# A change to a kernel

A Trainium2 kernel in Tile for eight cores. Each change is traced through the code before it is run; then its result is given, and at the end why.

## The inputs

From the reference program:

~~~python
kernel_name = 'mk_adaln_d1_jaxref_r8_7c9596'
~~~

The reference program's inputs, by name, type and shape, before any split over the cores:

~~~text
L0_attn_x: bfloat16 [4, 1024, 128]
L0_attn_W_q: bfloat16 [128, 128]
L0_attn_W_k: bfloat16 [128, 128]
L0_attn_W_v: bfloat16 [128, 128]
L0_attn_W_o: bfloat16 [128, 128]
L0_attn_gn_weight: bfloat16 [128]
L0_attn_gn_bias: bfloat16 [128]
L0_ffn_router_w: bfloat16 [8, 128]
L0_ffn_router_b: bfloat16 [8]
L0_ffn_w1: bfloat16 [8, 512, 128]
L0_ffn_b1: bfloat16 [8, 512]
L0_ffn_w2: bfloat16 [8, 128, 512]
L0_ffn_b2: bfloat16 [8, 128]
L0_ffn_ln_w: bfloat16 [128]
L0_ffn_ln_b: bfloat16 [128]
L0_c: bfloat16 [4, 128]
L0_wmod: bfloat16 [128, 768]
~~~

## The kernel

This version passes the check below.

~~~python
import numpy as np
import ml_dtypes
import concourse.bass as bass
import concourse.tile as tile
from concourse import mybir
BF = mybir.dt.bfloat16
F32 = mybir.dt.float32
U32 = mybir.dt.uint32
ALU = mybir.AluOpType
ACT = mybir.ActivationFunctionType
ENG = mybir.EngineType
RG = [list(range(8))]
AX = ("core_a", "core_b", "hbm")
NH, DH, T = 16, 8, 512
def input_shard_spec():
    return {
        "L0_attn_x": (("core_a", "core_b"), "hbm", None),
        "L0_c": (("core_a", "core_b"), None),
        "L0_ffn_w1": (AX, None, None),
        "L0_ffn_w2": (AX, None, None),
    }
def _consts():
    gam = 1.0 - 2.0 ** (-5.0 - np.arange(NH, dtype=np.float64))
    gch = np.repeat(gam, DH)
    p = np.arange(128)
    i = np.arange(T)
    ident = np.eye(128)
    qtab = gch[:, None] ** i[None, :] / np.sqrt(DH)
    tok = (np.arange(4) * 128)[None, :, None] + p[:, None, None]
    vtab = gch[None, None, :] ** (-tok)
    mask = ((p % 64)[:, None] <= np.arange(64)[None, :]).astype(float)
    bd = (p[:, None] // 8 == p[None, :] // 8).astype(float)
    hm = ((p // 8) % 4)[:, None] == np.arange(4)[None, :]
    iota8 = np.broadcast_to(np.arange(8.0), (128, 8))
    zf = np.eye(128)
    zf[0, :] = -1.0
    zf[:, 0] = 0.0
    sel = np.zeros((128, 8, 128))
    sel[np.arange(8), np.arange(8), 0] = 1.0
    ca = np.concatenate([ident, mask, bd, iota8], 1).astype(ml_dtypes.bfloat16)
    cb = np.concatenate([qtab, vtab.reshape(128, 512)], 1).astype(ml_dtypes.bfloat16)
    bdg = bd * (gch**T)[:, None]
    cf = np.concatenate([bd / 8192.0, bdg, hm.astype(float)], 1).astype(np.float32)
    cc = np.concatenate([zf, sel.reshape(128, 1024)], 1).astype(ml_dtypes.bfloat16)
    return ca, cb, cf, cc
def kernel(tc: tile.TileContext, ins: dict, outs: list) -> None:
    with tc.manual_schedule(
        engines={ENG.PE, ENG.DVE, ENG.Activation, ENG.Pool, ENG.SP}
    ):
        _body(tc, ins, outs)
def _body(tc, ins, outs):
    from contextlib import ExitStack
    nc = tc.nc
    x = ins["L0_attn_x"]
    out = outs[0]
    tabs = _consts()
    ca_d, cb_d, cf_d, cz_d = (
        nc.inline_tensor(t, name=f"tabs_{i}") for i, t in enumerate(tabs)
    )
    V, S_, PE, G = nc.vector, nc.scalar, nc.tensor, nc.gpsimd
    XAX = mybir.AxisListType.X
    with ExitStack() as es:
        pool = es.enter_context(tc.sbuf_pool(name="sb", bufs=1))
        work = es.enter_context(tc.sbuf_pool(name="wk", bufs=4))
        ps = es.enter_context(tc.psum_pool(name="ps", bufs=1))
        def sb(shape, dt, name):
            return pool.tile(shape, dt, name=name)
        def bank(b, shape, dt, name):
            return ps.tile(shape, dt, name=name, tag=f"bank{b}", bufs=1)
        w_mine = sb([128, 2, 512], BF, "w_mine")
        w1_all = sb([128, 8, 512], BF, "w1_all")
        w2_all = sb([128, 8, 512], BF, "w2_all")
        sx_mine = sb([128, 8], F32, "sx_mine")
        sx_all = sb([128, 18, 8], F32, "sx_all")
        st_mine = sb([128, 2, 4], F32, "st_mine")
        st_all = sb([128, 8, 8], F32, "st_all")
        o_mine = sb([128, 4, 128], BF, "o_mine")
        o_lo = sb([128, 8, 256], BF, "o_lo")
        o_hi = [sb([64, 8, 256], BF, f"o_hi{j}") for j in range(2)]
        o_all = [o_lo[:], o_hi[0][:], o_hi[1][:]]
        x_own = sb([128, 4, 128], BF, "x_own")
        w1n = sb([128, 4, 128], BF, "w1n")
        w2n = sb([128, 512], BF, "w2n")
        wn = sb([128, 4, 128], BF, "wn")
        cat = sb([128, 328], BF, "cat")
        cbt = sb([128, 1024], BF, "cbt")
        czt = sb([128, 1152], BF, "czt")
        cft = sb([128, 260], F32, "cft")
        rwn = sb([8, 128], BF, "rwn")
        c_col = sb([128, 1], BF, "c_col")
        gn_col = sb([128, 2], BF, "gn_col")
        wmod = sb([128, 768], BF, "wmod")
        b1n = sb([128, 512], BF, "b1n")
        b2x = sb([128, 4, 128], BF, "b2x")
        cwb = sb([128, 128], BF, "cwb")
        rb = sb([1, 8], BF, "rb")
        lnw = sb([128, 128], BF, "lnw")
        lnb = sb([128, 128], BF, "lnb")
        vz = sb([128, 4, 4, 128], BF, "vz")
        eps5 = sb([128, 1], F32, "eps5")
        eps12 = sb([128, 1], F32, "eps12")
        mhalf = sb([128, 2], F32, "mhalf")
        xn2 = sb([128, 4, 128], BF, "xn2")
        sink = sb([128, 1], F32, "sink")
        def col(ap):
            return ap.rearrange("o c -> c o")
        vpid = V.partition_id()
        vbase = V.snap(vpid & 6)
        cc = es.enter_context(
            tc.collective(
                replica_groups=RG,
                shared_outs=[
                    w1_all[:], w2_all[:], sx_all[:, 0:8, :], st_all[:],
                    o_lo[:], o_hi[0][:], o_hi[1][:],
                ],
                sems=7,
            )
        )
        es.enter_context(nc.allow_non_contiguous_dma(reason="columns of 128"))
        sync = nc.sync
        sync.dma_start(
            out=x_own[:, 0:2], in_=x[0, 0:256].rearrange("(p n) c -> p n c", n=2)
        )
        sync.dma_start(
            out=x_own[:, 2:4], in_=x[0, 256:512].rearrange("(n p) c -> p n c", p=128)
        )
        G.dma_start(out=cat[:], in_=ca_d[:, :])
        sync.dma_start(out=c_col[:], in_=col(ins["L0_c"][:, :]))
        sync.dma_start(out=wmod[:], in_=ins["L0_wmod"][:, :])
        sync.dma_start(out=wn[:, 2, :], in_=ins["L0_attn_W_v"][:, :])
        sync.dma_start(out=wn[:, 1, :], in_=ins["L0_attn_W_k"][:, :])
        sync.dma_start(out=wn[:, 0, :], in_=ins["L0_attn_W_q"][:, :])
        sync.dma_start(
            out=w1n[:], in_=ins["L0_ffn_w1"][0].rearrange("(p f) h -> p f h", f=4)
        )
        G.dma_start(out=w2n[:], in_=ins["L0_ffn_w2"][0])
        th = sb([128, 1], F32, "th")
        ebase = sb([128, 1], F32, "ebase")
        V.memset(ebase[:], float(np.exp(-1.0)))
        G.tensor_tensor(th[:], ebase[:], c_col[:], ALU.pow)
        G.memset(vz[:, 2:4], 0.0)
        sync.dma_start(out=wn[:, 3, :], in_=ins["L0_attn_W_o"][:, :])
        sync.dma_start(out=rwn[:], in_=ins["L0_ffn_router_w"][:, :])
        G.dma_start(out=gn_col[:, 0:1], in_=col(ins["L0_attn_gn_weight"][None, :]))
        G.dma_start(out=gn_col[:, 1:2], in_=col(ins["L0_attn_gn_bias"][None, :]))
        G.memset(b1n[:], 0.0)
        G.memset(b2x[:], 0.0)
        sync.dma_start(out=cbt[:], in_=cb_d[:, :])
        sync.dma_start(out=cft[:], in_=cf_d[:, :])
        sync.dma_start(out=czt[:], in_=cz_d[:, :])
        sync.dma_start(out=b1n[0:8, :], in_=ins["L0_ffn_b1"][:, :])
        sync.dma_start(
            out=lnw[:], in_=ins["L0_ffn_ln_w"][None, :].broadcast_to([128, 128])
        )
        sync.dma_start(
            out=lnb[:], in_=ins["L0_ffn_ln_b"][None, :].broadcast_to([128, 128])
        )
        for n in range(4):
            sync.dma_start(out=b2x[8 * n : 8 * n + 8, n, :], in_=ins["L0_ffn_b2"][:, :])
        sync.dma_start(out=rb[:], in_=ins["L0_ffn_router_b"][None, :])
        gpid = G.partition_id()
        pslot = G.snap((gpid & 6) + 9 - (gpid & 1) * 9)
        ident, mask = cat[:, 0:128], cat[:, 128:192]
        bd, iota8 = cat[:, 192:320], cat[:, 320:328]
        qtab, vtab = cbt[:, 0:512], cbt[:, 512:1024]
        gavg, bdg, hm = cft[:, 0:128], cft[:, 128:256], cft[:, 256:260]
        zf = czt[:, 0:128]
        def sel(e, k=8):
            return czt[0:k, 128 + 128 * e : 256 + 128 * e]
        wz = sb([128, 512], BF, "wz")
        V.memset(wz[:], 0.0)
        V.memset(eps5[:], 1e-5)
        V.memset(sink[:], 0.0)
        V.memset(sx_all[:, 8:18, :], 0.0)
        V.memset(eps12[:], 1e-12)
        V.memset(mhalf[:], -0.5)
        V.memset(xn2[:, :, 0:1], 1.0)
        V.memset(vz[:, 0:2], 0.0)
        ones = sb([128, 128], BF, "ones")
        def fill(b, count):
            u = bank(b, [128, 512], F32, "fill")
            for _ in range(count):
                PE.matmul(u[:], lhsT=wz[:, 0:128], rhs=wz[:], start=True, stop=True)
        fill(6, 6)
        scf = sb([128, 1], F32, "scf")
        sc = sb([128, 2], BF, "sc")
        st1 = sb([128, 4, 6], F32, "st1")
        mv1 = sb([128, 4, 2], F32, "mv1")
        rs1 = sb([128, 4], F32, "rs1")
        sh1 = sb([128, 1], F32, "sh1")
        S_.activation(sink[:], sink[:], ACT.Sqrt)
        for n in range(4):
            V.bn_stats(st1[:, n, :], x_own[:, n, :])
        for n in range(4):
            V.bn_aggr(mv1[:, n, :], st1[:, n, :])
        S_.activation(rs1[:], mv1[:, :, 1], ACT.Sqrt, bias=eps5[:])
        V.tensor_scalar(th[:], th[:], 1.0, None, ALU.add)
        V.reciprocal(th[:], th[:])
        V.tensor_tensor(scf[:], th[:], c_col[:], ALU.mult)
        V.reciprocal(rs1[:], rs1[:])
        V.tensor_copy(sc[:, 0:1], scf[:])
        mod_ps = bank(1, [128, 6], F32, "mod_ps")
        modc = sb([128, 6], F32, "modc")
        sa, ca1, sbm, cb1 = (modc[:, k : k + 1] for k in range(4))
        wt_ps = bank(0, [128, 384], BF, "wt_ps")
        w1_ps = bank(2, [128, 512], BF, "w1_ps")
        wT = sb([128, 384], BF, "wT")
        def mod_col(n, k):
            plus = n in (1, 3)
            for j in range(2):
                PE.matmul(
                    mod_ps[:, n : n + 1], lhsT=wmod[:, k * 128 : (k + 1) * 128],
                    rhs=sc[:, j : j + 1], start=(j == 0), stop=(j == 1 and not plus),
                )
            if plus:
                PE.matmul(
                    mod_ps[:, n : n + 1], lhsT=ident, rhs=xn2[:, 0, 0:1],
                    start=False, stop=True,
                )
        owr = sb([128, 136], BF, "owr")
        xn = sb([128, 4, 128], BF, "xn")
        hT = sb([128, 512], BF, "hT")
        hTv = [
            hT[:, 0:256].rearrange("c (p n) -> c n p", n=2),
            hT[:, 256:512].rearrange("c (n p) -> c n p", p=128),
        ]
        xt = [bank(4 + h, [128, 2, 128], BF, f"xt{h}") for h in range(2)]
        V.scalar_tensor_tensor(
            sh1[:], mv1[:, 3, 0:1], -1.0, rs1[:, 3:4], ALU.mult, ALU.mult
        )
        for n in range(4):
            if n < 3:
                V.tensor_scalar(
                    xn[:, n, :], x_own[:, n, :], mv1[:, n, 0:1], rs1[:, n : n + 1],
                    ALU.subtract, ALU.mult,
                )
            else:
                S_.activation(
                    xn[:, n, :], x_own[:, n, :], ACT.Identity, bias=sh1[:],
                    scale=rs1[:, n : n + 1],
                )
            if n == 0:
                V.tensor_tensor(sc[:, 1:2], scf[:], sc[:, 0:1], ALU.subtract)
                for m, k in enumerate((0, 1, 3, 4, 2, 5)):
                    mod_col(m, k)
            PE.transpose(xt[n // 2][:, n % 2, :], xn[:, n, :], ident)
            if n == 1:
                for k in (2, 1, 0):
                    PE.transpose(wt_ps[:, k * 128 : (k + 1) * 128], wn[:, k, :], ident)
            if n == 2:
                V.tensor_copy(modc[:], mod_ps[:])
        S_.activation(hTv[0], xt[0][:], ACT.Identity, bias=sa, scale=ca1)
        S_.copy(wT[:], wt_ps[:])
        V.tensor_scalar(hTv[1], xt[1][:], ca1, sa, ALU.mult, ALU.add)
        for f in range(4):
            PE.transpose(w1_ps[:, f * 128 : (f + 1) * 128], w1n[:, f, :], ident)
        S_.copy(w_mine[:, 0, :], w1_ps[:])
        gc = sb([128, 2], F32, "gc")
        gt1 = sb([128, 2], F32, "gt1")
        gbs = sb([128, 2], BF, "gbs")
        gbd = sb([128, 2, 128], BF, "gbd")
        gb = sb([128, 128], F32, "gb")
        wog = sb([128, 128], F32, "wog")
        gnf = sb([128, 2], F32, "gnf")
        gnb_rep = sb([128, 128], BF, "gnb_rep")
        wo = owr[:, 0:128]
        g = modc[:, 4:6]
        G.tensor_scalar(gc[:], g, -0.25, None, ALU.min)
        G.tensor_scalar(gt1[:], g, 0.25, -0.25, ALU.max, ALU.add)
        G.tensor_tensor(gc[:], gc[:], gt1[:], ALU.add)
        G.tensor_scalar(gt1[:], g, 0.0, 0.5, ALU.is_ge, ALU.mult)
        G.tensor_tensor(gc[:], gc[:], gt1[:], ALU.add)
        G.tensor_scalar(wn[:, 3, :], wn[:, 3, :], gc[:, 0:1], None, ALU.mult)
        inc_w1 = cc.remote_dma_broadcast_einops(
            w1_all[:], w_mine[:, 0, :], remote_sem=cc.sems[0], repeat="R p f -> S p R f"
        )
        G.memset(ones[:], 1.0)
        G.tensor_copy(gbs[:, 0:1], gc[:, 1:2])
        G.tensor_tensor(gbs[:, 1:2], gc[:, 1:2], gbs[:, 0:1], ALU.subtract)
        G.tensor_tensor(
            gbd[:], ident[:, None, :].to_broadcast([128, 2, 128]),
            gbs[:, :, None].to_broadcast([128, 2, 128]), ALU.mult,
        )
        G.memset(cwb[:], 0.0)
        q_ps = bank(0, [128, 512], F32, "q_ps")
        kT_ps = bank(4, [128, 512], F32, "kT_ps")
        v_ps = bank(6, [128, 4, 128], F32, "v_ps")
        k_ps = bank(7, [128, 4, 128], F32, "k_ps")
        PE.matmul(q_ps[:], lhsT=wT[:, 0:128], rhs=hT[:], start=True, stop=True)
        PE.matmul(kT_ps[:], lhsT=wT[:, 128:256], rhs=hT[:], start=True, stop=True)
        for dst, o in ((v_ps, 256), (k_ps, 128)):
            for t in range(4):
                PE.matmul(
                    dst[:, t, :], lhsT=hT[:, t * 128 : (t + 1) * 128],
                    rhs=wT[:, o : o + 128], start=True, stop=True,
                )
        o_ps = bank(3, [128, 136], BF, "o_ps")
        PE.transpose(o_ps[:, 0:128], wn[:, 3, :], ident)
        PE.transpose(o_ps[:, 128:136], rwn[:], ident[0:8, 0:8])
        w2_ps = bank(0, [128, 512], BF, "w2_ps")
        for f in range(4):
            PE.transpose(w2_ps[:, f * 128 : (f + 1) * 128], w2n[:, f::4], ident)
        fill(2, 2)
        gb_ps = bank(3, [128, 128], F32, "gb_ps")
        for j in range(2):
            PE.matmul(
                gb_ps[:], lhsT=ones[:], rhs=gbd[:, j, :], start=(j == 0), stop=(j == 1)
            )
        fill(2, 1)
        qT = sb([128, 512], BF, "qT")
        kT = sb([128, 512], BF, "kT")
        ktok = sb([128, 4, 128], BF, "ktok")
        qm = sb([128, 8, 4, 64], BF, "qm")
        qTv = qT[:].rearrange("p (c i) -> p c i", i=64)
        S_.copy(kT[:], kT_ps[:])
        S_.copy(owr[:], o_ps[:])
        V.tensor_tensor(qT[:], q_ps[:], qtab, ALU.mult)
        S_.mul(qm[:, :, 3, :], qTv, hm[:, 3:4])
        for m in range(3):
            V.tensor_scalar(qm[:, :, m, :], qTv, hm[:, m : m + 1], None, ALU.mult)
        S_.copy(ktok[:], k_ps[:])
        S_.copy(gb[:], gb_ps[:])
        S_.copy(w_mine[:, 1, :], w2_ps[:])
        def vz_view(t, p0, p1, order):
            zv = vz[p0:p1, t, :, :].rearrange("p m f -> p (m f)")
            mr = [[136, 4], [32, 4]] if order == "mr" else [[32, 4], [136, 4]]
            return bass.AP(
                tensor=zv.tensor, offset=zv.offset, ap=[list(zv.ap[0])] + mr + [[1, 8]]
            )
        for t in range(4):
            V.tensor_tensor(
                vz_view(t, 0, 128, "mr"),
                v_ps[:, t, :].rearrange("p (r m e) -> p m r e", r=4, m=4),
                vtab[:, t * 128 : (t + 1) * 128].rearrange(
                    "p (r m e) -> p m r e", r=4, m=4
                ),
                ALU.mult,
            )
        A = [sb([128, 4, 4, 64], BF, f"a{r}") for r in range(4)]
        Ar = sb([128, 8, 512], BF, "Ar")
        sc_ps = {}
        def scores(tp, r, b):
            sp = bank(b, [128, 512], F32, f"sc{tp}{r}")
            sc_ps[tp, r] = sp
            return sp
        def score_mm(tp, rs):
            for w in range(2):
                for r in rs:
                    for s in range(2):
                        c = 4 * tp + 2 * w + s
                        PE.matmul(
                            sc_ps[tp, r][64 * s : 64 * s + 64, w * 256 : w * 256 + 256],
                            lhsT=kT[32 * r : 32 * r + 32, c * 64 : c * 64 + 64],
                            rhs=qm[32 * r : 32 * r + 32, c, :, :],
                            start=True, stop=True,
                        )
        def score_copy(tp, r):
            S_.copy(Ar[:, 4 * tp + r, :], sc_ps[tp, r][:])
        def score_mask(tp, r, direct=False, eng=V):
            src = sc_ps[tp, r][:] if direct else Ar[:, 4 * tp + r, :]
            eng.tensor_tensor(
                A[r][:, 2 * tp : 2 * tp + 2].rearrange("p w m i -> p (w m) i"),
                src.rearrange("p (w i) -> p w i", i=64),
                mask[:, None, :].to_broadcast([128, 8, 64]),
                ALU.mult,
            )
        S = sb([128, 8, 128], BF, "S")
        stm = sb([128, 128], F32, "stm")
        sts = [bank(6, [128, 4, 128], F32, "stA"), bank(7, [128, 4, 128], F32, "stB")]
        def st_mm(c, t, p1, start):
            PE.matmul(
                sts[c // 4][:, c % 4, :], lhsT=ktok[0:p1, t, :],
                rhs=vz_view(t, 0, p1, "rm"), start=start, stop=True,
                skip_group_check=True,
            )
        def states(c):
            for t in range(c // 2):
                st_mm(c, t, 128, c == 4 and t == 0)
            if c % 2:
                st_mm(c, c // 2, 64, False)
        bdc = bd[:, None, :]
        for r, b in zip(range(4), (2, 1, 5, 3)):
            scores(0, r, b)
        score_mm(0, (0, 1, 2, 3))
        scores(1, 0, 0)
        scores(1, 1, 4)
        score_mm(1, (0, 1))
        score_mask(0, 0, direct=True)
        for r in (1, 3):
            score_copy(0, r)
        M = sb([128, 128], BF, "M")
        S_.mul(M[:], zf, cb1)
        S_.copy(M[:, 0:1], sbm)
        score_mask(0, 1, eng=G)
        score_mask(0, 3, eng=G)
        for t in range(4):
            st_mm(0, t, 128, t == 0)
        for c in range(1, 4):
            states(c)
        score_mask(0, 2, direct=True)
        V.tensor_tensor(stm[:], sts[0][:, 0, :], bdg, ALU.mult)
        V.tensor_reduce(
            sx_mine[:], stm[:].rearrange("p (h e) -> p e h", e=8), XAX, ALU.add
        )
        inc_x = cc.remote_dma_broadcast_einops(
            sx_all[:, 0:8, :], sx_mine[:], remote_sem=cc.sems[1],
            repeat="R p f -> S p R f",
        )
        inc_w2 = cc.remote_dma_broadcast_einops(
            w2_all[:], w_mine[:, 1, :], remote_sem=cc.sems[2], repeat="R p f -> S p R f"
        )
        V.tensor_tensor(
            S[:, 1:4, :], sts[0][:, 1:4, :], bdc.to_broadcast([128, 3, 128]), ALU.mult
        )
        scores(1, 2, 2)
        scores(1, 3, 1)
        score_mm(1, (2, 3))
        for c in range(4, 8):
            states(c)
        for r in (3, 0, 1, 2):
            score_copy(1, r)
        score_mask(1, 0)
        V.tensor_tensor(
            S[:, 4:8, :], sts[1][:], bdc.to_broadcast([128, 4, 128]), ALU.mult
        )
        Sp = sb([128, 128], BF, "Sp")
        score_mask(1, 3, eng=G)
        cc.wait_inc(cc.sems[1], inc_x, acquire=[sx_all[:, 0:8, :]])
        G.tensor_tensor(
            Sp[:].rearrange("p (h e) -> p h e", e=8),
            bd.rearrange("p (h e) -> p h e", e=8),
            sx_all[:, bass.ds(pslot, 1), :].to_broadcast([128, 16, 8]),
            ALU.mult,
        )
        for r in (1, 2):
            score_mask(1, r)
        G.tensor_copy(gnf[:], gn_col[:])
        G.tensor_scalar(wog[:], wo, gnf[:, 0:1], None, ALU.mult)
        G.tensor_copy(gnb_rep[:], gn_col[:, 1:2].to_broadcast([128, 128]))
        wf = sb([128, 8, 512], BF, "wf")
        fb = {}
        def fold_mm(e, b):
            u = bank(b, [128, 512], F32, f"fold{e}")
            fb[e] = u
            PE.matmul(u[:], lhsT=M[:], rhs=w1_all[:, e, :], start=True, stop=False)
            PE.matmul(
                u[:].rearrange("p (f q) -> p f q", f=4), lhsT=sel(e, 128),
                rhs=b1n[:].rearrange("e (q f) -> e f q", f=4),
                start=False, stop=True,
            )
        def fold_out(e, copy=S_.copy):
            copy(wf[:, e, :], fb[e][:])
        y = {}
        def values(t):
            u = t % 2
            for s in range(2):
                c = 2 * t + s
                if c > 0:
                    PE.matmul(
                        y[t // 2, s][:, u, :], lhsT=S[:, c, :],
                        rhs=qT[:, c * 64 : c * 64 + 64],
                        start=(u == 0), stop=False, skip_group_check=True,
                    )
            for m in range(4):
                for s in range(2):
                    for r in range(4):
                        PE.matmul(
                            y[t // 2, s][32 * r : 32 * r + 32, u, :],
                            lhsT=vz[64 * s : 64 * s + 64, t, m, 32 * r : 32 * r + 32],
                            rhs=A[r][64 * s : 64 * s + 64, t, m, :],
                            start=(t == 0 and s == 0 and m == 0), stop=False,
                            skip_group_check=True,
                        )
        qv = qT[:].rearrange("p (a t s i) -> p a s t i", a=2, s=2, i=64)
        ysq = sb([128, 4, 128], BF, "ysq")
        yT = sb([128, 512], BF, "yT")
        yTv = yT[:].rearrange("p (a t s i) -> p a s t i", a=2, s=2, i=64)
        for a, bs in enumerate(((5, 3), (6, 7))):
            for s in range(2):
                y[a, s] = bank(bs[s], [128, 2, 64], F32, f"y{a}{s}")
            values(2 * a)
            values(2 * a + 1)
            if a == 0:
                cc.wait_inc(cc.sems[0], inc_w1, acquire=[w1_all[:]])
                fold_mm(0, 0)
                fold_out(0)
                fill(4, 1)
            for s in range(2):
                PE.matmul(
                    y[a, s][:], lhsT=Sp[:], rhs=qv[:, a, s], start=False, stop=True,
                    skip_group_check=True,
                )
            for s in range(2):
                k = 2 * a + s
                V.tensor_scalar(
                    yTv[:, a, s], y[a, s][:], 1.0, 0.0, ALU.mult, ALU.add,
                    accum_out=st_mine[:, 0, k : k + 1],
                )
                S_.activation(
                    ysq[:, 2 * a + 1 - s, :], y[a, 1 - s][:].rearrange("p t i -> p (t i)"),
                    ACT.Square, accum_out=st_mine[:, 1, 2 * a + 1 - s : 2 * a + 2 - s],
                )
        inc_s = cc.remote_dma_broadcast_einops(
            st_all[:], st_mine[:].rearrange("p k j -> p (k j)"), remote_sem=cc.sems[3], repeat="R p f -> S p R f"
        )
        lwg = sb([128, 128], F32, "lwg")
        lbg = sb([128, 128], F32, "lbg")
        fold_mm(1, 4)
        fold_mm(2, 2)
        fold_mm(3, 1)
        fold_out(1)
        fold_out(2)
        fold_out(3)
        G.tensor_tensor(lwg[:], lnw[:], gb[:], ALU.mult)
        G.tensor_tensor(lbg[:], lnb[:], gb[:], ALU.mult)
        x2 = [bank(6 + h, [128, 2, 128], F32, f"x2_{h}") for h in range(2)]
        def residual_mm(h):
            PE.matmul(
                x2[h][:], lhsT=ident, rhs=x_own[:, 2 * h : 2 * h + 2, :],
                start=True, stop=False, skip_group_check=True,
            )
            PE.matmul(
                x2[h][:], lhsT=gnb_rep[:], rhs=wo[:, None, :].to_broadcast([128, 2, 128]),
                start=False, stop=False, skip_group_check=True,
            )
        residual_mm(0)
        cc.wait_inc(cc.sems[3], inc_s, acquire=[st_all[:]])
        st_sum = sb([128, 8], F32, "st_sum")
        V.tensor_tensor(
            st_sum[:], st_all[:, bass.ds(vbase, 1), :].rearrange("p o f -> p (o f)"),
            st_all[:, bass.ds(vbase + 1, 1), :].rearrange("p o f -> p (o f)"), ALU.add,
        )
        gs = bank(5, [128, 2, 4], F32, "gs")
        PE.matmul(gs[:].rearrange("p k j -> p (k j)"), lhsT=gavg, rhs=st_sum[:], start=True, stop=True)
        nv = sb([128, 1], F32, "nv")
        rsg = sb([128, 1], F32, "rsg")
        gsc = sb([128, 2], F32, "gsc")
        gm = gsc[:, 0:1]
        V.tensor_reduce(gsc[:], gs[:], XAX, ALU.add)
        V.scalar_tensor_tensor(nv[:], gm, gm, gsc[:, 1:2], ALU.mult, ALU.subtract)
        S_.activation(rsg[:], nv[:], ACT.Sqrt, bias=eps5[:], scale=-1.0)
        ynT = sb([128, 512], BF, "ynT")
        wogr = sb([128, 128], BF, "wogr")
        for h in range(2):
            hs = slice(256 * h, 256 * h + 256)
            V.tensor_scalar(ynT[:, hs], yT[:, hs], gm, None, ALU.subtract)
        V.reciprocal(rsg[:], rsg[:])
        V.tensor_scalar(wogr[:], wog[:], rsg[:], None, ALU.mult)
        for e, b in ((4, 0), (5, 4)):
            fold_mm(e, b)
            fold_out(e)
        residual_mm(1)
        rr_ps = bank(3, [128, 136], F32, "rr_ps")
        for n in range(4):
            PE.matmul(
                x2[n // 2][:, n % 2, :], lhsT=ynT[:, n:256:2] if n < 2 else ynT[:, 128 * n : 128 * n + 128], rhs=wogr[:],
                start=False, stop=True, skip_group_check=True,
            )
        PE.matmul(rr_ps[:, 0:128], lhsT=M[:], rhs=ident, start=True, stop=True)
        PE.matmul(rr_ps[:, 128:136], lhsT=M[:], rhs=owr[:, 128:136], start=True, stop=False)
        PE.matmul(rr_ps[:, 128:136], lhsT=sel(0, 1), rhs=rb[:], start=False, stop=True)
        rrf = sb([128, 136], BF, "rrf")
        S_.copy(rrf[:], rr_ps[:])
        fold_mm(6, 2)
        fold_mm(7, 1)
        fill(0, 2)
        st3 = sb([128, 4, 6], F32, "st3")
        mv3 = sb([128, 4, 2], F32, "mv3")
        rs3 = sb([128, 4], F32, "rs3")
        h2T = sb([128, 4, 128], BF, "h2T")
        x2b = sb([128, 4, 128], F32, "x2b")
        def ln2_stats(h):
            for n in (2 * h, 2 * h + 1):
                V.bn_stats(st3[:, n, :], x2[h][:, n % 2, :])
        def ln2_aggr(h):
            hs = slice(2 * h, 2 * h + 2)
            for n in (2 * h, 2 * h + 1):
                V.bn_aggr(mv3[:, n, :], st3[:, n, :])
            S_.activation(rs3[:, hs], mv3[:, hs, 1], ACT.Sqrt, bias=eps5[:])
        x2t = [bank((5, 3)[h], [128, 2, 128], BF, f"x2t{h}") for h in range(2)]
        def ln2_apply(n):
            h = n // 2
            V.tensor_scalar(
                xn2[:, n, 1:128], x2[h][:, n % 2, 1:128], mv3[:, n, 0:1],
                rs3[:, n : n + 1], ALU.subtract, ALU.mult,
            )
        def ln2_turn(n):
            PE.transpose(x2t[n // 2][:, n % 2, :], xn2[:, n, :], ident)
        def x2_out(h):
            hs = slice(2 * h, 2 * h + 2)
            V.tensor_tensor(
                x2b[:, hs, :], x2[h][:], lbg[:, None, :].to_broadcast([128, 2, 128]),
                ALU.add,
            )
        ln2_stats(0)
        ln2_aggr(0)
        fold_out(6)
        ln2_stats(1)
        V.reciprocal(rs3[:, 0:2], rs3[:, 0:2])
        ln2_aggr(1)
        S_.activation(sink[:], sink[:], ACT.Gelu)
        for n in range(2):
            ln2_apply(n)
            ln2_turn(n)
        V.reciprocal(rs3[:, 2:4], rs3[:, 2:4])
        x2_out(0)
        V.tensor_copy(h2T[:, 0:2, :], x2t[0][:])
        ln2_apply(2)
        ln2_apply(3)
        x2_out(1)
        acc = sb([128, 4, 128], F32, "acc")
        cw = sb([128, 4, 8], F32, "cw")
        groups = ((0, 1), (2,), (3,))
        order = [(q, e) for q in range(3) for e in range(8)]
        ublocks = [(q, e, j) for q, e in order for j in range(len(groups[q]))]
        NS = len(order)
        ring = (0, 4, 2, 6)
        vbank = (5, 7)
        MISC = 3
        gt = {}
        nu = [0]
        def layer1(count):
            for i in range(nu[0], min(nu[0] + count, len(ublocks))):
                q, e, j = ublocks[i]
                ns = groups[q]
                k = len(ns)
                if j == 0:
                    gt[q, e] = work.tile([128, 4, 128 * k], BF, name="g", tag=f"g{k}")
                u = bank(ring[i % 4], [128, 4 // k, 128 * k], F32, f"u{q}_{e}_{j}")
                fs = range(4 // k * j, 4 // k * (j + 1))
                for f in fs:
                    PE.matmul(
                        u[:, f - fs[0], :], lhsT=wf[:, e, f * 128 : (f + 1) * 128],
                        rhs=h2T[:, ns[0] : ns[-1] + 1, :], start=True, stop=True,
                    )
                S_.activation(gt[q, e][:, fs[0] : fs[-1] + 1, :], u[:], ACT.Gelu)
            nu[0] += count
        vb = {}
        def layer2(i):
            q, e = order[i]
            k = len(groups[q])
            v = bank((5, 7, 3)[i] if i < 3 else (1, 5, 7)[i % 3], [128, k, 128], F32, f"v{q}_{e}")
            vb[i] = v
            for w in range(k):
                for f in range(4):
                    PE.matmul(
                        v[:, w, :], lhsT=gt[q, e][:, f, w * 128 : (w + 1) * 128],
                        rhs=w2_all[:, e, f * 128 : (f + 1) * 128],
                        start=(f == 0), stop=(f == 3),
                    )
        accs = [acc, sb([128, 4, 128], F32, "accb")]
        def combine(i):
            q, e = order[i]
            for w, n in enumerate(groups[q]):
                a = accs[e % 2][:, n, :]
                if e < 2:
                    V.tensor_scalar(
                        a, vb[i][:, w, :], cw[:, n, e : e + 1], None, ALU.mult
                    )
                else:
                    V.scalar_tensor_tensor(
                        a, vb[i][:, w, :], cw[:, n, e : e + 1],
                        a, ALU.mult, ALU.add,
                    )
        def add_residual(q):
            a = accs[1 if q else 0][:, groups[q][0] : groups[q][-1] + 1, :]
            V.tensor_tensor(a, a, i_ps[q][:], ALU.add)
        def join(q):
            ns = slice(groups[q][0], groups[q][-1] + 1)
            V.tensor_tensor(acc[:, ns, :], acc[:, ns, :], accs[1][:, ns, :], ALU.add)
        top = sb([128, 4, 8], F32, "top")
        tix = sb([128, 4, 8], U32, "tix")
        tif = sb([128, 4, 2], F32, "tif")
        dl = sb([128, 4, 1], F32, "dl")
        eq = sb([128, 2, 4, 8], F32, "eq")
        wt = sb([128, 2, 4, 1], F32, "wt")
        def router_a():
            for n in range(4):
                V.max(top[:, n, :], lg[:, n, :])
            V.tensor_tensor(dl[:], top[:, :, 0:1], top[:, :, 1:2], ALU.subtract)
            for n in range(4):
                V.max_index(tix[:, n, :], top[:, n, :], lg[:, n, :])
            V.tensor_copy(tif[:], tix[:, :, 0:2])
        def router_b():
            S_.activation(dl[:], dl[:], ACT.Tanh, scale=0.5)
            for k in range(2):
                V.tensor_tensor(
                    eq[:, k, :, :], iota8[:, None, :].to_broadcast([128, 4, 8]),
                    tif[:, :, k : k + 1].to_broadcast([128, 4, 8]), ALU.is_equal,
                )
            for k in range(2):
                V.tensor_scalar(
                    wt[:, k, :, 0], dl[:, :, 0], 0.5 - k, 0.5, ALU.mult, ALU.add
                )
            for k in range(2):
                V.tensor_tensor(
                    eq[:, k, :, :], eq[:, k, :, :],
                    wt[:, k, :, :].to_broadcast([128, 4, 8]), ALU.mult,
                )
            V.tensor_tensor(cw[:], eq[:, 0], eq[:, 1], ALU.add)
        layer1(2)
        ln2_turn(2)
        layer1(1)
        ln2_turn(3)
        V.tensor_copy(h2T[:, 2:4, :], x2t[1][:])
        fold_out(7, V.tensor_copy)
        layer1(1)
        lg = bank(MISC, [128, 4, 8], F32, "lg")
        for n in range(4):
            PE.matmul(
                lg[:, n, :], lhsT=h2T[:, n, :], rhs=rrf[:, 128:136], start=True, stop=True
            )
        router_a()
        cc.wait_inc(cc.sems[2], inc_w2, acquire=[w2_all[:]])
        layer2(0)
        cwT = sb([128, 128], BF, "cwT")
        def cw_transpose():
            cwT_ps = bank(MISC, [128, 128], BF, "cwT_ps")
            PE.transpose(cwT_ps[:], cwb[:], ident)
            V.tensor_copy(cwT[:], cwT_ps[:])
        i_ps = {}
        def residual(q):
            ns = groups[q]
            i_ps[q] = bank(MISC, [128, len(ns), 128], F32, f"i_ps{q}")
            for w, n in enumerate(ns):
                PE.matmul(
                    i_ps[q][:, w, :], lhsT=h2T[:, n, :], rhs=rrf[:, 0:128],
                    start=True, stop=False,
                )
                PE.matmul(
                    i_ps[q][:, w, :], lhsT=cwT[:], rhs=b2x[:, n, :],
                    start=False, stop=True,
                )
        st4 = sb([128, 4, 6], F32, "st4")
        mv4 = sb([128, 4, 2], F32, "mv4")
        rs4 = sb([128, 4], F32, "rs4")
        z = sb([128, 4, 128], F32, "z")
        incs = {}
        def finish(q):
            ns = groups[q]
            hs = slice(ns[0], ns[-1] + 1)
            for n in ns:
                V.bn_stats(st4[:, n, :], acc[:, n, :])
                yield
            for n in ns:
                V.bn_aggr(mv4[:, n, :], st4[:, n, :])
            if q < 2:
                G.tensor_scalar(rs4[:, hs], mv4[:, hs, 1], 1e-12, None, ALU.add)
                G.tensor_tensor(rs4[:, hs], rs4[:, hs], mhalf[:, 0 : len(ns)], ALU.pow)
            else:
                S_.activation(rs4[:, hs], mv4[:, hs, 1], ACT.Sqrt, bias=eps12[:])
            if q == 1:
                n = ns[0]
                G.tensor_scalar(
                    z[:, n, :], acc[:, n, :], mv4[:, n, 0:1], rs4[:, n : n + 1],
                    ALU.subtract, ALU.mult,
                )
                G.tensor_tensor(z[:, n], z[:, n], lwg[:], ALU.mult)
                G.tensor_tensor(o_mine[:, n], z[:, n], x2b[:, n], ALU.add)
            else:
                for n in ns:
                    yield
                    V.scalar_tensor_tensor(
                        z[:, n, :], acc[:, n, :], mv4[:, n, 0:1], lwg[:],
                        ALU.subtract, ALU.mult,
                    )
                if q == 2:
                    V.reciprocal(rs4[:, hs], rs4[:, hs])
                for n in ns:
                    yield
                    V.scalar_tensor_tensor(
                        o_mine[:, n, :], z[:, n, :], rs4[:, n : n + 1], x2b[:, n, :],
                        ALU.mult, ALU.add,
                    )
            src = o_mine[:, ns[0] : ns[-1] + 1, :].rearrange("p n c -> p (n c)")
            if q == 0:
                pat = dict(repeat="R p f -> S p R f")
            else:
                pat = dict(repeat="R (p two) f -> S p R (two f)", sizes={"two": 2})
            incs[q] = cc.remote_dma_broadcast_einops(
                o_all[q], src, remote_sem=cc.sems[4 + q], **pat
            )
        def store(q):
            cc.wait_inc(cc.sems[4 + q], incs[q], acquire=[o_all[q]])
            flat = out[:, :, :].flatten()
            if q == 0:
                dst = flat.rearrange("(r h p f) -> h p r f", r=8, h=2, p=128)[0]
            else:
                dst = flat.rearrange("(r h p f) -> h p r f", r=8, h=4, p=64)[1 + q]
            sync.dma_start(out=dst, in_=o_all[q])
        closing = iter(())
        for i in range(NS):
            q, e = order[i]
            if i:
                layer2(i)
            if i == 4:
                cw_transpose()
            if e == (1 if q else 5):
                residual(q)
            layer1(len(groups[q]))
            if i == 0:
                router_b()
            if q and e == 2:
                add_residual(q)
            combine(i)
            if i == 1:
                V.tensor_copy(cwb[:, 0:32], cw[:].rearrange("p n e -> p (n e)"))
            if i == 5:
                add_residual(q)
            if e == 7:
                join(q)
            next(closing, None)
            if e == 7:
                closing = finish(q)
                if q == 2:
                    for _ in closing:
                        pass
        for q in range(3):
            store(q)
~~~

## The check

Each version is built for the chip and then run in the instruction-level simulator with its race detector on. The run must end, and the outputs must be finite and agree with the reference within bounds. A version can fail by a data race, a semaphore race, a deadlock, NaN or inf, wrong values, a read of memory that it has not written, or a refusal by the build. The simulator fills memory that was never written with NaN and refuses most reads of bytes that still belong to an earlier tile. Tile gives a tile its slot at its first write; tiles of one tag take their slots in the order in which the code first writes them, while other ready work may be reordered; a deadlock over slots is found when the kernel is built.

## Change 1, to the kernel above

~~~diff
--- before.py
+++ after.py
@@ -141,23 +141,17 @@
         G.memset(vz[:, 2:4], 0.0)
         sync.dma_start(out=wn[:, 3, :], in_=ins["L0_attn_W_o"][:, :])
         sync.dma_start(out=rwn[:], in_=ins["L0_ffn_router_w"][:, :])
-        G.dma_start(out=gn_col[:, 0:1], in_=col(ins["L0_attn_gn_weight"][None, :]))
-        G.dma_start(out=gn_col[:, 1:2], in_=col(ins["L0_attn_gn_bias"][None, :]))
-        G.memset(b1n[:], 0.0)
-        G.memset(b2x[:], 0.0)
         sync.dma_start(out=cbt[:], in_=cb_d[:, :])
         sync.dma_start(out=cft[:], in_=cf_d[:, :])
         sync.dma_start(out=czt[:], in_=cz_d[:, :])
-        sync.dma_start(out=b1n[0:8, :], in_=ins["L0_ffn_b1"][:, :])
         sync.dma_start(
             out=lnw[:], in_=ins["L0_ffn_ln_w"][None, :].broadcast_to([128, 128])
         )
         sync.dma_start(
             out=lnb[:], in_=ins["L0_ffn_ln_b"][None, :].broadcast_to([128, 128])
         )
-        for n in range(4):
-            sync.dma_start(out=b2x[8 * n : 8 * n + 8, n, :], in_=ins["L0_ffn_b2"][:, :])
-        sync.dma_start(out=rb[:], in_=ins["L0_ffn_router_b"][None, :])
+        sync.dma_start(out=gn_col[:, 0:1], in_=col(ins["L0_attn_gn_weight"][None, :]))
+        sync.dma_start(out=gn_col[:, 1:2], in_=col(ins["L0_attn_gn_bias"][None, :]))
         gpid = G.partition_id()
         pslot = G.snap((gpid & 6) + 9 - (gpid & 1) * 9)
         ident, mask = cat[:, 0:128], cat[:, 128:192]
@@ -196,9 +190,8 @@
         S_.activation(rs1[:], mv1[:, :, 1], ACT.Sqrt, bias=eps5[:])
         V.tensor_scalar(th[:], th[:], 1.0, None, ALU.add)
         V.reciprocal(th[:], th[:])
+        V.reciprocal(rs1[:], rs1[:])
         V.tensor_tensor(scf[:], th[:], c_col[:], ALU.mult)
-        V.reciprocal(rs1[:], rs1[:])
-        V.tensor_copy(sc[:, 0:1], scf[:])
         mod_ps = bank(1, [128, 6], F32, "mod_ps")
         modc = sb([128, 6], F32, "modc")
         sa, ca1, sbm, cb1 = (modc[:, k : k + 1] for k in range(4))
@@ -207,10 +200,11 @@
         wT = sb([128, 384], BF, "wT")
         def mod_col(n, k):
             plus = n in (1, 3)
-            for j in range(2):
+            last = 0 if n < 4 else 1
+            for j in range(last + 1):
                 PE.matmul(
                     mod_ps[:, n : n + 1], lhsT=wmod[:, k * 128 : (k + 1) * 128],
-                    rhs=sc[:, j : j + 1], start=(j == 0), stop=(j == 1 and not plus),
+                    rhs=sc[:, j : j + 1], start=(j == 0), stop=(j == last and not plus),
                 )
             if plus:
                 PE.matmul(
@@ -225,33 +219,40 @@
             hT[:, 256:512].rearrange("c (n p) -> c n p", p=128),
         ]
         xt = [bank(4 + h, [128, 2, 128], BF, f"xt{h}") for h in range(2)]
+        def normalise(n):
+            V.tensor_scalar(
+                xn[:, n, :], x_own[:, n, :], mv1[:, n, 0:1], rs1[:, n : n + 1],
+                ALU.subtract, ALU.mult,
+            )
+        def turn(n):
+            PE.transpose(xt[n // 2][:, n % 2, :], xn[:, n, :], ident)
+        normalise(0)
+        V.tensor_copy(sc[:, 0:1], scf[:])
         V.scalar_tensor_tensor(
             sh1[:], mv1[:, 3, 0:1], -1.0, rs1[:, 3:4], ALU.mult, ALU.mult
         )
-        for n in range(4):
-            if n < 3:
-                V.tensor_scalar(
-                    xn[:, n, :], x_own[:, n, :], mv1[:, n, 0:1], rs1[:, n : n + 1],
-                    ALU.subtract, ALU.mult,
-                )
-            else:
-                S_.activation(
-                    xn[:, n, :], x_own[:, n, :], ACT.Identity, bias=sh1[:],
-                    scale=rs1[:, n : n + 1],
-                )
-            if n == 0:
-                V.tensor_tensor(sc[:, 1:2], scf[:], sc[:, 0:1], ALU.subtract)
-                for m, k in enumerate((0, 1, 3, 4, 2, 5)):
-                    mod_col(m, k)
-            PE.transpose(xt[n // 2][:, n % 2, :], xn[:, n, :], ident)
-            if n == 1:
-                for k in (2, 1, 0):
-                    PE.transpose(wt_ps[:, k * 128 : (k + 1) * 128], wn[:, k, :], ident)
-            if n == 2:
-                V.tensor_copy(modc[:], mod_ps[:])
+        normalise(1)
+        V.tensor_tensor(sc[:, 1:2], scf[:], sc[:, 0:1], ALU.subtract)
+        normalise(2)
+        S_.activation(
+            xn[:, 3, :], x_own[:, 3, :], ACT.Identity, bias=sh1[:], scale=rs1[:, 3:4]
+        )
+        turn(0)
+        for m, k in enumerate((0, 1, 3, 4)):
+            mod_col(m, k)
+        turn(1)
+        V.tensor_copy(modc[:, 0:4], mod_ps[:, 0:4])
+        for k in (1, 0, 2):
+            PE.transpose(wt_ps[:, k * 128 : (k + 1) * 128], wn[:, k, :], ident)
+        turn(2)
+        turn(3)
+        for m, k in ((4, 2), (5, 5)):
+            mod_col(m, k)
         S_.activation(hTv[0], xt[0][:], ACT.Identity, bias=sa, scale=ca1)
-        S_.copy(wT[:], wt_ps[:])
+        V.tensor_copy(wT[:, 0:256], wt_ps[:, 0:256])
+        S_.copy(wT[:, 256:384], wt_ps[:, 256:384])
         V.tensor_scalar(hTv[1], xt[1][:], ca1, sa, ALU.mult, ALU.add)
+        V.tensor_copy(modc[:, 4:6], mod_ps[:, 4:6])
         for f in range(4):
             PE.transpose(w1_ps[:, f * 128 : (f + 1) * 128], w1n[:, f, :], ident)
         S_.copy(w_mine[:, 0, :], w1_ps[:])
@@ -270,10 +271,10 @@
         G.tensor_tensor(gc[:], gc[:], gt1[:], ALU.add)
         G.tensor_scalar(gt1[:], g, 0.0, 0.5, ALU.is_ge, ALU.mult)
         G.tensor_tensor(gc[:], gc[:], gt1[:], ALU.add)
-        G.tensor_scalar(wn[:, 3, :], wn[:, 3, :], gc[:, 0:1], None, ALU.mult)
         inc_w1 = cc.remote_dma_broadcast_einops(
             w1_all[:], w_mine[:, 0, :], remote_sem=cc.sems[0], repeat="R p f -> S p R f"
         )
+        G.tensor_scalar(wn[:, 3, :], wn[:, 3, :], gc[:, 0:1], None, ALU.mult)
         G.memset(ones[:], 1.0)
         G.tensor_copy(gbs[:, 0:1], gc[:, 1:2])
         G.tensor_tensor(gbs[:, 1:2], gc[:, 1:2], gbs[:, 0:1], ALU.subtract)
@@ -281,7 +282,13 @@
             gbd[:], ident[:, None, :].to_broadcast([128, 2, 128]),
             gbs[:, :, None].to_broadcast([128, 2, 128]), ALU.mult,
         )
+        G.memset(b1n[:], 0.0)
+        G.memset(b2x[:], 0.0)
         G.memset(cwb[:], 0.0)
+        sync.dma_start(out=b1n[0:8, :], in_=ins["L0_ffn_b1"][:, :])
+        for n in range(4):
+            sync.dma_start(out=b2x[8 * n : 8 * n + 8, n, :], in_=ins["L0_ffn_b2"][:, :])
+        sync.dma_start(out=rb[:], in_=ins["L0_ffn_router_b"][None, :])
         q_ps = bank(0, [128, 512], F32, "q_ps")
         kT_ps = bank(4, [128, 512], F32, "kT_ps")
         v_ps = bank(6, [128, 4, 128], F32, "v_ps")
@@ -294,18 +301,10 @@
                     dst[:, t, :], lhsT=hT[:, t * 128 : (t + 1) * 128],
                     rhs=wT[:, o : o + 128], start=True, stop=True,
                 )
-        o_ps = bank(3, [128, 136], BF, "o_ps")
-        PE.transpose(o_ps[:, 0:128], wn[:, 3, :], ident)
-        PE.transpose(o_ps[:, 128:136], rwn[:], ident[0:8, 0:8])
+        fill(2, 3)
         w2_ps = bank(0, [128, 512], BF, "w2_ps")
         for f in range(4):
             PE.transpose(w2_ps[:, f * 128 : (f + 1) * 128], w2n[:, f::4], ident)
-        fill(2, 2)
-        gb_ps = bank(3, [128, 128], F32, "gb_ps")
-        for j in range(2):
-            PE.matmul(
-                gb_ps[:], lhsT=ones[:], rhs=gbd[:, j, :], start=(j == 0), stop=(j == 1)
-            )
         fill(2, 1)
         qT = sb([128, 512], BF, "qT")
         kT = sb([128, 512], BF, "kT")
@@ -313,14 +312,11 @@
         qm = sb([128, 8, 4, 64], BF, "qm")
         qTv = qT[:].rearrange("p (c i) -> p c i", i=64)
         S_.copy(kT[:], kT_ps[:])
-        S_.copy(owr[:], o_ps[:])
         V.tensor_tensor(qT[:], q_ps[:], qtab, ALU.mult)
         S_.mul(qm[:, :, 3, :], qTv, hm[:, 3:4])
         for m in range(3):
             V.tensor_scalar(qm[:, :, m, :], qTv, hm[:, m : m + 1], None, ALU.mult)
         S_.copy(ktok[:], k_ps[:])
-        S_.copy(gb[:], gb_ps[:])
-        S_.copy(w_mine[:, 1, :], w2_ps[:])
         def vz_view(t, p0, p1, order):
             zv = vz[p0:p1, t, :, :].rearrange("p m f -> p (m f)")
             mr = [[136, 4], [32, 4]] if order == "mr" else [[32, 4], [136, 4]]
@@ -382,15 +378,15 @@
         for r, b in zip(range(4), (2, 1, 5, 3)):
             scores(0, r, b)
         score_mm(0, (0, 1, 2, 3))
-        scores(1, 0, 0)
         scores(1, 1, 4)
-        score_mm(1, (0, 1))
+        score_mm(1, (1,))
         score_mask(0, 0, direct=True)
         for r in (1, 3):
             score_copy(0, r)
         M = sb([128, 128], BF, "M")
         S_.mul(M[:], zf, cb1)
         S_.copy(M[:, 0:1], sbm)
+        S_.copy(w_mine[:, 1, :], w2_ps[:])
         score_mask(0, 1, eng=G)
         score_mask(0, 3, eng=G)
         for t in range(4):
@@ -412,14 +408,15 @@
         V.tensor_tensor(
             S[:, 1:4, :], sts[0][:, 1:4, :], bdc.to_broadcast([128, 3, 128]), ALU.mult
         )
+        scores(1, 3, 1)
+        scores(1, 0, 0)
         scores(1, 2, 2)
-        scores(1, 3, 1)
-        score_mm(1, (2, 3))
+        score_mm(1, (3, 0, 2))
         for c in range(4, 8):
             states(c)
-        for r in (3, 0, 1, 2):
+        for r in (1, 3, 0, 2):
             score_copy(1, r)
-        score_mask(1, 0)
+        score_mask(1, 1)
         V.tensor_tensor(
             S[:, 4:8, :], sts[1][:], bdc.to_broadcast([128, 4, 128]), ALU.mult
         )
@@ -432,10 +429,8 @@
             sx_all[:, bass.ds(pslot, 1), :].to_broadcast([128, 16, 8]),
             ALU.mult,
         )
-        for r in (1, 2):
+        for r in (0, 2):
             score_mask(1, r)
-        G.tensor_copy(gnf[:], gn_col[:])
-        G.tensor_scalar(wog[:], wo, gnf[:, 0:1], None, ALU.mult)
         G.tensor_copy(gnb_rep[:], gn_col[:, 1:2].to_broadcast([128, 128]))
         wf = sb([128, 8, 512], BF, "wf")
         fb = {}
@@ -484,7 +479,19 @@
                 cc.wait_inc(cc.sems[0], inc_w1, acquire=[w1_all[:]])
                 fold_mm(0, 0)
                 fold_out(0)
-                fill(4, 1)
+                o_ps = bank(4, [128, 136], BF, "o_ps")
+                PE.transpose(o_ps[:, 0:128], wn[:, 3, :], ident)
+                PE.transpose(o_ps[:, 128:136], rwn[:], ident[0:8, 0:8])
+                gb_ps = bank(1, [128, 128], F32, "gb_ps")
+                for j in range(2):
+                    PE.matmul(
+                        gb_ps[:], lhsT=ones[:], rhs=gbd[:, j, :],
+                        start=(j == 0), stop=(j == 1),
+                    )
+                S_.copy(owr[:], o_ps[:])
+                S_.copy(gb[:], gb_ps[:])
+                G.tensor_copy(gnf[:], gn_col[:])
+                G.tensor_scalar(wog[:], wo, gnf[:, 0:1], None, ALU.mult)
             for s in range(2):
                 PE.matmul(
                     y[a, s][:], lhsT=Sp[:], rhs=qv[:, a, s], start=False, stop=True,
~~~

### Trace

1. Hunks, in the order of the diff.
 - Loads: `gn_col` goes from the G queue to `sync`. The memsets of `b1n` and `b2x`, and the loads of `b1n`, `b2x` and `rb`, leave this place.
 - `rs1` reciprocal comes before `scf`; the copy to `sc[:, 0:1]` moves down.
 - `mod_col`: columns 0 to 3 of `mod_ps` (bank 1) use only `sc[:, 0:1]`; columns 4 and 5 use both.
 - The LN1 loop is unrolled. `modc` is copied as 0:4 and then 4:6. `wT` is copied 0:256 by V and 256:384 by S_ from `wt_ps` (bank 0).
 - G: `wn[:, 3, :]` is scaled after the `inc_w1` send. The memsets and SP loads of `b1n`, `b2x` and `rb` land here.
 - `o_ps` and `gb_ps` leave bank 3 and go to banks 4 and 1 inside `if a == 0`, with the `owr`, `gb`, `gnf` and `wog` work. `fill(2, 2)` is replaced by `fill(2, 3)`; `fill(4, 1)` goes.
 - The copy of `w2_ps` to `w_mine[:, 1]` moves behind `M`.
 - Second-half scores are reordered: (1,1) early on bank 4, then (1,3), (1,0), (1,2) on banks 1, 0, 2. Copies run 1, 3, 0, 2; masks run 1, then G on 3, then 0 and 2.

2. Loads. `b1n` is written by `G.memset(b1n[:], 0.0)` and then `sync.dma_start(out=b1n[0:8, :]...)`, still in that order. Its first reader is `fold_mm(0, 0)`, much later. `b2x` and `rb` are read in `residual` and `rr_ps`, later still. Could SP block something needed by G? SP now waits for G's memset, which sits behind the `inc_w1` send. All other SP input loads are printed before that point, and SP's remaining printed work is the final stores. `inc_w1` needs `w_mine[:, 0, :]`, hence `w1n` and `ident`, both requested earlier. No cycle.

3. `gn_col` on SP: bf16 source to bf16 destination, so no cast is asked of a hardware queue. `G.tensor_copy(gnf[:], gn_col[:])` and the `gnb_rep` copy read it later under the same name. Closed.

4. `mod_col` by hand. n=0: `last`=0, one matmul, start and stop both true. n=1: start true, stop false, then the `ident` matmul with start false and stop true. n=2 is like 0, n=3 like 1. n=4: `last`=1, j=0 starts, j=1 stops. No group is open when the next one starts. The Trainium skill's PSUM page says a first matmul clears the bits of the whole bank but not the data, so finished columns 0 to 3 keep their values. Closed.

5. Does `sc[:, 1:2]` exist before columns 4 and 5? V writes `sc[:, 0:1]` after `normalise(0)` and `sc[:, 1:2]` after `normalise(1)`; PE reaches `mod_col(4, 2)` after `turn(3)`. The values are there.

6. Does V reading `mod_ps[:, 0:4]` collide with PE writing columns 4 and 5? Same tile and bank, different engines: Tile orders two engines within one bank of a tensor. The read is printed before the writes, so PE waits. Could PE waiting there block V? V's copy needs only columns 0 to 3, already issued on PE. Then V does `wT[:, 0:256]`, for which all three transposes precede `turn(2)` on PE, and then `hTv[1]`, which needs `turn(3)`; these too precede `mod_col(4, 2)`. V ends with `modc[:, 4:6]`. No cycle.

7. `wT` in two halves: V and S_ both read bank 0. The PSUM page counts read against read as a collision, so the question is real. Both are accesses to the one tile `wt_ps`, whose bank accesses from two engines are serialised, V first as printed. S_ has `hTv[0]` in front, which needs `xt[0]` and `modc[:, 0:4]`; neither depends on S_ work behind it. The columns 0:256 and 256:384 cover q, k and v. Closed.

8. Precision. Columns 0 to 3 lose the low part of `sc`. A bf16 rounding is at most about 2^-9 relative per element, with mixed signs over 128 terms. What uses them is rounded to bf16 anyway: `hT`, and `M` from `cb1` and `sbm`. The gates in columns 4 and 5, which pass a step at zero (`ALU.is_ge`), keep both parts. A router choice near a tie could flip, but `M`, `h2T` and `rrf` already carry roundings of that size. A small residual risk under F.

9. `wn[:, 3, :]` is scaled in place by G; `PE.transpose(o_ps[:, 0:128], wn[:, 3, :], ident)` comes later in the text, so it reads the scaled matrix. `gbd` and `ones` likewise precede `gb_ps`.

10. Tag orders. Bank 0: wt, q, w2, sc10, fold0, fold4. Bank 1: mod, sc01, sc13, gb, fold3. Bank 2: w1, fills, sc00, sc12, fold2. Bank 4: xt0, kT, sc11, o_ps, fold1. Bank 5: xt1, sc02, y00. Bank 3: sc03, y01, rr. Each must be free before PE reaches its successor.

11. sc10 on bank 0 needs `S_.copy(w_mine[:, 1, :], w2_ps[:])`. S_ runs kT, qm, ktok, score copies 01 and 03, the two `M` writes, then this copy. sc01 and sc03 come from `score_mm(0, ...)`; `cb1` and `sbm` come from V. None needs sc10. sc13 needs score copy 01, and sc12 needs V's `score_mask(0, 0, direct=True)`, behind V's vz products, whose `v_ps` is complete. sc11 needs only the kT copy. All precede.

12. States: stA on bank 6 needs V's four vz products; stB on bank 7 needs the ktok copy. V's `stm` needs state 0 from PE, issued before `score_mm(1, (3, 0, 2))`, which depends on no later V work. Closed.

13. Coverage of the second half: copies r=1,3,0,2; masks 1 on V, 3 on G, 0 and 2 on V. Each reads `Ar[:, 4 + r, :]` after its copy, so A[0..3] are fully written before `values(2)`.

14. The block at a=0. PE: fold0, o_ps on bank 4 (after score copy 11), gb_ps on bank 1 (after score copy 13). S_: `fold_out(0)`, owr, gb, then Square. G: `Sp` comes before `gnf` and `wog`, so the `Sp` matmul does not wait on `wog`; `wog` waits on owr, which waits on PE's transposes, which wait on earlier G work. No cycle. y00 and y01 stay open on banks 5 and 3 while PE writes banks 4, 1 and 0, so their bits are not cleared.

15. Moved readers: `wo` in `wog` and `residual_mm`, `owr[:, 128:136]` in `rr_ps`, and `gb` in `lwg` and `lbg` all follow the new writes. G touches only SBUF here: gnf, gn_col, wog, owr.

16. Sends: `inc_w2` is printed after the moved `w_mine[:, 1, :]` copy, so it reads finished bytes. Semaphore indices 0 to 6 and their waits are unchanged.

17. Weighing. No cycle, missing write or unordered access was found. The riskiest new access is the pair of readers on `wt_ps`, closed by the same-tile bank ordering of step 7. What remains is the precision of step 8, small against existing roundings. The forecast is a pass.

Verdict before the run: it passes the check (chance of passing: 86 in 100).

### Result

The version passed the check.

## Why change 1 passed

A near version read memory that it had not written, or went out of bounds:

~~~text
concourse.bass_interp.WorkerFailure: Worker process crashed during simulation: 1 (exit code 1), 2 (exit code 1), 3 (exit code 1), 4 (exit code 1), 5 (exit code 1)
Worker 1 raised RuntimeError: Attempt to read data for sbuf tensor owr_213 (id: 53) accessed memory that's uninitialized
(The other workers' errors are in this exception's `raised`, and on stderr.)
~~~

From that version to this one:

~~~diff
--- before.py
+++ after.py
@@ -432,6 +432,4 @@
         for r in (0, 2):
             score_mask(1, r)
-        G.tensor_copy(gnf[:], gn_col[:])
-        G.tensor_scalar(wog[:], wo, gnf[:, 0:1], None, ALU.mult)
         G.tensor_copy(gnb_rep[:], gn_col[:, 1:2].to_broadcast([128, 128]))
         wf = sb([128, 8, 512], BF, "wf")
@@ -493,4 +491,6 @@
                 S_.copy(owr[:], o_ps[:])
                 S_.copy(gb[:], gb_ps[:])
+                G.tensor_copy(gnf[:], gn_col[:])
+                G.tensor_scalar(wog[:], wo, gnf[:, 0:1], None, ALU.mult)
             for s in range(2):
                 PE.matmul(
~~~

The riskiest move is `owr`. The change takes `S_.copy(owr[:], o_ps[:])` from before the scores into the `if a == 0` block. `wo = owr[:, 0:128]` is read by `G.tensor_scalar(wog[:], wo, gnf[:, 0:1], None, ALU.mult)`, which used to stand after the last score masks, ahead of that block. The version moves this line and the `gnf` copy behind the new `owr` copy, so Tile sees the write first and makes G wait for it.

The near version differs only in those two G lines: it left them after `score_mask(1, r)`, while the `owr` copy stood later in the text. A read traced before any write has no earlier writer to wait for. Its run stopped with `Attempt to read data for sbuf tensor owr_213 (id: 53) accessed memory that's uninitialized`; the message names the buffer, and the `wog` line is the only printed read of `owr` ahead of the copy.

The deciding rule comes from the code's order and the message: a dependency runs from an earlier printed write to a later read. The other readers, `residual_mm` and the router matmul on `owr[:, 128:136]`, come after the block in both versions. The moved G lines cannot stall the `Sp` matmul, since `Sp` is written before them on G.

On a chip. No chip run of this version is shown, and a pass in the simulator leaves that open.

The trace in hindsight. The forecast was right. Step 15 decided it: it lists `wo` in `wog` among the moved readers and finds them after the new writes; step 14 checks that G's wait on `owr` closes no cycle. One figure is false: step 8 bounds a bf16 rounding by about 2^-9, but a bf16 significand has 8 bits with the implicit one, so rounding to nearest can err by up to about 2^-8, twice as much. The step's conclusion does not turn on that factor, and no other false step was found. The pass settles in the simulator the doubt of step 8 about dropping the low part of `sc` for columns 0 to 3, and in the build the slot orders of steps 10 to 12. Step 8's statement that the loss is small was an estimate until this run.

To carry over. When the write of a buffer is moved later in a Tile kernel, look for every read of it, including reads through a view under another name such as `wo`, and check that each is still printed after the write.
